# A change to a kernel

A Trainium2 kernel in raw Bass. Each change is traced through the code before it is run; then its result is given, and at the end why.

## The inputs

The reference program's inputs, by name, type and shape:

~~~text
x: float32 [64, 128, 256]
ctx_1024: float32 [64, 128, 256]
_lenS2: int32 [64]
mask_Bx1xSxS2_if1: int32 [64, 1, 128, 128]
L0_xattn_w_q: float32 [256, 256]
L0_xattn_b_q: float32 [256]
L0_xattn_w_k: float32 [256, 256]
L0_xattn_b_k: float32 [256]
L0_xattn_w_v: float32 [256, 256]
L0_xattn_b_v: float32 [256]
L0_xattn_w_o: float32 [256, 256]
L0_xattn_b_o: float32 [256]
L0_ffn_W1: float32 [1024, 256]
L0_ffn_b1: float32 [1024]
L0_ffn_W2: float32 [256, 1024]
L0_ffn_b2: float32 [256]
L1_xattn_W_q: float32 [256, 256]
L1_xattn_W_k: float32 [256, 256]
L1_xattn_W_v: float32 [256, 256]
L1_xattn_W_o: float32 [256, 256]
L1_ffn_W_base: float32 [256, 256]
L1_ffn_b_base: float32 [256]
L1_ffn_Wd1: float32 [8, 256, 64]
L1_ffn_bd1: float32 [8, 64]
L1_ffn_Wd2: float32 [8, 64, 256]
L1_ffn_bd2: float32 [8, 256]
L1_ffn_Wa_down: float32 [8, 256, 64]
L1_ffn_ba_down: float32 [8, 64]
L1_ffn_Wa_up: float32 [8, 64, 256]
L1_ffn_ba_up: float32 [8, 256]
~~~

## The kernel

This version passes the check below. Parts that the changes do not touch are left out, as marked.

~~~python
from contextlib import ExitStack
import numpy as np
import concourse.bass as bass
from concourse import mybir
F32 = mybir.dt.float32
F16 = mybir.dt.float16
BF16 = mybir.dt.bfloat16
I32 = mybir.dt.int32
U32 = mybir.dt.uint32
ALU = mybir.AluOpType
ACT = mybir.ActivationFunctionType
AX = mybir.AxisListType
RADD = bass.bass_isa.ReduceOp.add
P = 128
B = 64
D = 256
KD = D // P
H = 16
HD = D // H
F = 1024
KF = F // P
E = 8
R = 64
CB = 4
NC = 2
IB = CB * NC
ITERS = B // IB
CT = CB * P
AW = KD * R + D + 1
UNITS = 2 * IB
UH = H // 2
PAIRS = H // 2
EARLY_K = (10, 14)
LAG = 3
EPS = 1e-5
HUGE = 3e38
ROUND = 1.5 * 2.0 ** 23
SCALE = 0.25
FILL = (-4e9, -4e6)
def carry(eng, tally):
    eng.sem_inc(tally, 1)
def part_index(l, c, j, m):
    return ((2 * l + 1 - j) * NC + c) * KD + m
class Signal:
    def __init__(self, sem, per):
        self.sem, self.per = sem, per
    def prime(self, eng):
        eng.sem_inc(self.sem, self.per)
    def done(self, eng, it, n):
        if isinstance(it, int) and it * self.per + n + 1 <= 0:
            return
        eng.wait_ge(self.sem, it * self.per + (self.per + n + 1))
    def past(self, eng, it, n):
        self.done(eng, it, n - self.per)
    def slot(self, eng, it, n, slots):
        if n >= slots:
            self.done(eng, it, n - slots)
        else:
            self.past(eng, it, self.per + n - slots)
def build(nc, x, ctx_in, lens, mask, wq0, bq0, wk0, bk0, wv0, bv0, wo0, bo0, w1t, b1, w2t, b2,
          wq1, wk1, wv1, wo1, w_base, wd1, bd1, wd2, bd2, adapters, out):
    with ExitStack() as ctx:
        def sb(name, shape, dt):
            return ctx.enter_context(nc.sbuf_tensor(name, shape, dt))
        def pb(name, shape):
            return ctx.enter_context(nc.psum_tensor(name, shape, F32))
        def sem(name):
            return ctx.enter_context(nc.semaphore(name))
        wq = [sb(f"wq{l}", [P, KD, D], F32) for l in range(2)]
# ... lines 70 to 94 left out
        bound = sb("bound", [P, 2, IB, P], BF16)
        xn = [sb(f"xn{c}", [P, CB, D], F32) for c in range(NC)]
        xT = [sb(f"xT{c}", [P, KD, CT], F32) for c in range(NC)]
        stats = sb("stats", [P, IB, 6], F32)
        mv = sb("mv", [P, IB, 2], F32)
# ... lines 100 to 103 left out
        kst = sb("kst", [P, NC, 4, 2, KD, CT], F16)
        v2 = sb("v2", [P, NC, CB, PAIRS, 4, HD], F32)
        sm = sb("sm", [P, 4, UH, P], F32)
        mx = sb("mx", [P, 4, UH], F32)
        pT = sb("pT", [P, 2, UH, P], F32)
        mixed = sb("mixed", [P, 2, 4 * P], F32)
        attT = mixed[:, :, 0:2 * P]
        work = sb("work", [P, 2, 2, CT], F32)
        acc = sb("acc", [P, NC * CB * E], F32)
        lneg = sb("lneg", [1, NC * CB * E], F32)
        lmax = sb("lmax", [1, NC * CB, 8], F32)
        lidx = sb("lidx", [1, NC * CB, 8], U32)
        adapter = sb("adapter", [P, CB, AW], F32)
        dws = adapter[:, :, 0:KD * R].rearrange("p b (k r) -> p b k r", k=KD)
        ups = adapter[0:R + 2, :, KD * R:KD * R + D]
        aT = sb("aT", [R + 2, CT], F32)
        ctx_ld = sm[:, 0:2].rearrange("p s h t -> p (s h t)").rearrange("p (b d) -> p b d", d=D)
        x_ld = sm[:, 2:4].rearrange("p s h t -> p (s h t)").rearrange("p (b d) -> p b d", d=D)
        mask_ld = pT[:, 0].rearrange("p h t -> p (h t)").rearrange("p (b t) -> p b t", t=P).bitcast(I32)
        xs16 = [xT[c][:].rearrange("p k t -> p (k t)").bitcast(F16)
                .rearrange("p (s k t) -> p s k t", s=2, k=KD) for c in range(NC)]
        hh = [qst[:, 0].rearrange("p r k t -> p (r k) t"), packed[:, 0].rearrange("p a b k t -> p (a b k) t")]
        hl = [qst[:, 1].rearrange("p r k t -> p (r k) t"), packed[:, 1].rearrange("p a b k t -> p (a b k) t")]
        hd = [qst[:, c].rearrange("p r k t -> p (r k t)").bitcast(F32)
              .rearrange("p (m t) -> p m t", m=E // 2) for c in range(NC)]
        w1_ld = kst[:, 0].rearrange("p r s k t -> p (r s k t)").bitcast(F32)[:, 0:KD * F]
        w2_ld = kst[:, 1].rearrange("p r s k t -> p (r s k t)").bitcast(F32)[:, 0:KF * D]
        S = [pb(f"psS{k}", [P, 1024]) for k in range(2)]
        T = [pb(f"psT{k}", [P, 512]) for k in range(2)]
        V = pb("psV", [P, 512])
        O = pb("psO", [P, 512])
        def signal(name, per):
            return Signal(sem(name), per)
        ctxT_ready = signal("ctxT_ready", NC)
        xT_ready = signal("xT_ready", 4 * NC)
        q_ready = signal("q_ready", 2 * NC)
        k_ready = signal("k_ready", 2 * NC)
        v_ready = signal("v_ready", 2 * NC)
        scores_ready = signal("scores_ready", 2 * UNITS)
        probsT_ready = signal("probsT_ready", 4 * UNITS)
        mixed_ready = signal("mixed_ready", 2 * IB)
        oproj_ready = signal("oproj_ready", 2 * IB)
        h_ready = signal("h_ready", KF)
        ffn_ready = signal("ffn_ready", NC)
# ... lines 148 to 151 left out
        up_ready = signal("up_ready", NC)
        ctxT_copied = signal("ctxT_copied", NC)
        xT_copied = signal("xT_copied", 4 * NC)
# ... lines 155 to 161 left out
        a_relu = signal("a_relu", NC * CB)
        bound_part = signal("bound_part", 2)
        bound_ready = signal("bound_ready", 2)
# ... lines 165 to 167 left out
        qk_low = signal("qk_low", 2 * NC * 2 * KD)
        v_copied = signal("v_copied", 2 * IB)
        masked = signal("masked", 2 * UNITS)
# ... lines 171 to 180 left out
        best_loss = signal("best_loss", NC * CB)
        expert_found = signal("expert_found", NC * CB)
        y_ready = signal("y_ready", NC)
        veps_ready = signal("veps_ready", 4 * NC)
        rstd_ready = signal("rstd_ready", 4 * NC)
        bias_added = signal("bias_added", 2 * NC)
        shifted = signal("shifted", 2 * UNITS)
        STACK_K = 16 * 2 * 4 * 4
        STACK = STACK_K + 16 * 4 * 4
        GATHER = 16 * CB
        x_loaded, ctx_loaded, mask_loaded = sem("x_loaded"), sem("ctx_loaded"), sem("mask_loaded")
        stacked = [sem(f"stacked{c}") for c in range(NC)]
        gathered = sem("gathered")
        stored = [sem(f"stored{c}") for c in range(NC)]
        w_loaded, ffn_w_loaded = sem("w_loaded"), sem("ffn_w_loaded")
        wd2_loaded = sem("wd2_loaded")
        consts_set, consts_ready = sem("consts_set"), sem("consts_ready")
        zeros_set, gamma_part, gamma_sum = sem("zeros_set"), sem("gamma_part"), sem("gamma_sum")
        quant, staged_free = sem("quant"), sem("staged_free")
        dve_tally, pool_tally, sp_tally = sem("dve_tally"), sem("pool_tally"), sem("sp_tally")
        xv = x.rearrange("b s d -> s b d")
        cv = ctx_in.rearrange("b s d -> s b d")
        mv_dram = mask.rearrange("b o q k -> q (b o) k")
        outv = out.rearrange("b s d -> s b d")
        def rows(w):
            return w.rearrange("(k p) n -> p k n", p=P)
        def col(b):
            return b.rearrange("(k p) -> p k", p=P)
        def everywhere(b):
            return b.rearrange("(a n) -> a n", a=1).to_broadcast([P, D])
        WEIGHTS = [(ctx_w[:], rows(src)) for ctx_w, src in (
            (wk[0], wk0), (wv[0], wv0), (wq[0], wq0), (wo[0], wo0), (wk[1], wk1), (wv[1], wv1),
            (wq[1], wq1), (wo[1], wo1), (wb, w_base))]
        WEIGHTS += [(bqk[:, 0, 0, :], col(bq0)), (bqk[:, 0, 1, :], col(bk0)),
                    (bvb[:, 0, :], everywhere(bv0)), (bob[:], everywhere(bo0)), (b2b[:], everywhere(b2)),
# ... lines 216 to 221 left out
        N_W = len(WEIGHTS)
        N_ZEROS = 3
        block = ctx.enter_context(nc.Block())
        @block.sync
        def _(sp):
            n_ffn = 0
            for dst, src in ((w1_ld.rearrange("p (k f) -> p k f", k=KD), w1t.rearrange("(k p) f -> p k f", p=P)),
                             (w2_ld.rearrange("p (k d) -> p k d", k=KF), w2t.rearrange("(k p) d -> p k d", p=P))):
                sp.dma_start(dst, src).then_inc(ffn_w_loaded, 16)
                n_ffn += 1
            sp.wait_ge(zeros_set, N_ZEROS)
            with nc.allow_non_contiguous_dma(reason="biases, one or a few for each partition, once"):
                for dst, src in WEIGHTS:
                    sp.dma_start(dst, src).then_inc(w_loaded, 16)
            def load(b0):
                sp.dma_start(ctx_ld, cv[:, bass.ds(b0, IB), :]).then_inc(ctx_loaded, 16)
                sp.dma_start(x_ld, xv[:, bass.ds(b0, IB), :]).then_inc(x_loaded, 16)
                sp.dma_start(mask_ld, mv_dram[:, bass.ds(b0, IB), :]).then_inc(mask_loaded, 16)
            def stack(it, l, c, j):
                scores_ready.done(sp, it, UNITS * (l - 1) + 8 * c + 7)
                if j == 0:
                    if l:
                        ffn_ready.done(sp, it, 0)
                    else:
                        recon_ready.past(sp, it, NC * E - 1)
                qk_high.done(sp, it, part_index(l, c, j, KD - 1))
                qk_low.done(sp, it, part_index(l, c, j, KD - 1))
                for quad in range(4):
                    part = quad // 2 if j == 0 else quad % 2
                    src = packed[:, c, j, part].rearrange("p k t -> p (k t)")
                    for r in range(4):
                        if j == 0:
                            sp.dma_start(qst[32 * quad:32 * quad + 32, c, r].rearrange("p k t -> p (k t)"),
                                         src[32 * r:32 * r + 32]).then_inc(stacked[c], 16)
                        else:
                            for s in range(2):
                                row = 32 * quad + HD * s
                                sp.dma_start(kst[row:row + HD, c, r, s].rearrange("p k t -> p (k t)"),
                                             src[32 * r + HD * s:32 * r + HD * s + HD])\
                                    .then_inc(stacked[c], 16)
            load(0)
            for c in range(NC):
                stack(-1, 2, c, 1)
            with sp.Fori(0, ITERS) as it:
                for c in range(NC):
                    stack(it, 0, c, 0)
                for c in range(NC):
                    stack(it, 1, c, 1)
                for c in range(NC):
                    stack(it, 1, c, 0)
                mixed_ready.done(sp, it, 2 * IB - 1)
                load((it + 1) % ITERS * IB)
                for c in range(NC):
                    if c:
                        up_ready.done(sp, it, c - 1)
                    else:
                        up_ready.past(sp, it, NC - 1)
                    for b in range(CB):
                        expert_found.done(sp, it, c * CB + b)
                        carry(sp, sp_tally)
                        e = sp.value_load(lidx[0:1, c * CB + b, 0:1], min_val=0, max_val=E - 1)
                        sp.dma_start(adapter[:, b, :], adapters[bass.ds(e, 1)].rearrange("a p n -> p (a n)"))\
                            .then_inc(gathered, 16)
                for c in range(NC):
                    stack(it, 2, c, 1)
            for c in range(NC):
                sp.wait_ge(stacked[c], ITERS * 2 * STACK + STACK_K + 16)
            for loaded in (ctx_loaded, x_loaded, mask_loaded):
                sp.wait_ge(loaded, 16 * (ITERS + 1))
            sp.wait_ge(stored[0], 16 * (ITERS + 1))
            sp.wait_ge(stored[1], 16 * (ITERS + 1))
        @block.gpsimd
        def _(pool):
            for s in (veps_ready, rstd_ready, bias_added, shifted):
                s.prime(pool)
            nc.gpsimd.memset(ident[:], 0.0).then_inc(consts_set, 1)
            nc.gpsimd.memset(sel[:], 0.0).then_inc(consts_set, 1)
            nc.gpsimd.memset(ones[:], 1.0).then_inc(consts_ready, 1)
            nc.gpsimd.memset(mhalf[:], -0.5).then_inc(consts_ready, 1)
# ... lines 301 to 351 left out
        def _(act):
# ... lines 353 to 359 left out
            def store(it, c):
                y_ready.done(act, it, c)
                act.dma_start(outv[:, bass.ds(it * IB + c * CB, CB), :],
                              xr[:, c * CB:c * CB + CB, :]).then_inc(stored[c], 16)
            def copy_xT(it, s, c):
# ... lines 365 to 373 left out
                if s == 1:
                    nc.scalar.activation(xs16[c][:, 0].rearrange("p k t -> p (k t)"), S[0][:], ACT.Copy)\
                        .then_inc(xT_copied.sem, 1)
                else:
                    nc.scalar.activation(xT[c][:].rearrange("p k t -> p (k t)"), S[0][:], ACT.Copy)\
                        .then_inc(xT_copied.sem, 1)
            def high_parts(it, l, c, j):
                (k_ready if j else q_ready).done(act, it, 2 * l + c)
                if j:
                    act.wait_ge(stacked[c], (it * 2 + l) * STACK + 16)
                elif l:
                    ffn_ready.done(act, it, 1)
                src = S[0] if j else S[1]
                for m in range(KD):
                    nc.scalar.activation(packed[:, c, j, 0, m], src[:, m * CT:m * CT + CT], ACT.Identity,
                                         bias=bqk[:, l % 2, j, m:m + 1]).then_inc(qk_high.sem, 1)
            def attention(it, l):
                for t in range(UNITS + 2 + LAG):
                    if l == 0 and t in EARLY_K:
                        high_parts(it, 1, EARLY_K.index(t), 1)
                    if t >= 6 and t % 2 == 0 and (t - 6) // 2 < IB:
                        g = l * IB + (t - 6) // 2
                        mixed_ready.done(act, it, g)
                        oproj_ready.slot(act, it, g, 2)
                        nc.scalar.activation(mixed[:, g % 2], V[:], ACT.Copy).then_inc(mixed_copied.sem, 1)
                    if 2 <= t < UNITS + 2:
                        g = UNITS * l + t - 2
                        shifted.done(act, it, g)
                        nc.scalar.activation(sm[:, g % 4], sm[:, g % 4], ACT.Exp, scale=SCALE)\
                            .then_inc(exp_done.sem, 1)
                    if LAG <= t < UNITS + LAG:
                        u = t - LAG
                        g = UNITS * l + u
                        if g >= 2:
                            mixed_ready.done(act, it, g // 2 - 1)
                        else:
                            mixed_ready.past(act, it, 2 * IB - 1)
                            bound_ready.done(act, it, 0)
                        for q in range(2):
                            probsT_ready.done(act, it, 2 * g + q)
                            nc.scalar.activation(pT[:, u % 2, 4 * q:4 * q + 4].rearrange("p h t -> p (h t)"),
                                                 T[q][:], ACT.Copy).then_inc(probsT_copied.sem, 1)
            def next_keys(it):
                for c in range(NC):
                    ctxT_ready.done(act, it, NC + c)
                    v_ready.done(act, it, 2 * NC - 1)
                    nc.scalar.activation(ctxT[:, c].rearrange("p k t -> p (k t)"), S[c][:], ACT.Copy)\
                        .then_inc(ctxT_copied.sem, 1)
                for c in range(NC):
                    high_parts(it, 2, c, 1)
            next_keys(-1)
            with act.Fori(0, ITERS) as it:
                for l in range(2):
# ... lines 427 to 430 left out
                    if l == 0:
                        for c in range(NC):
                            copy_xT(it, 1, c)
                            for m in range(KF):
# ... lines 435 to 440 left out
                                nc.scalar.activation(work[:, m // 2 % 2, m % 2],
                                                     S[(m // 2 + 1) % 2][:, (m % 2) * CT:(m % 2) * CT + CT],
                                                     ACT.Relu, bias=b1s[:, m:m + 1]).then_inc(h_relu.sem, 1)
                for c in range(NC):
                    copy_xT(it, 3, c)
                    scores_ready.done(act, it, 2 * UNITS - 1)
                    for m in range(E // 2):
                        if m % 2 == 0:
                            hd_ready.done(act, it, 2 * c + m // 2)
                        nc.scalar.activation(hd[c][:, m], S[(m // 2 + 1) % 2][:, (m % 2) * CT:(m % 2) * CT + CT],
                                             ACT.Relu, bias=bd1s[:, m:m + 1]).then_inc(hd_relu.sem, 1)
                    if c == 0:
                        loss_ready.past(act, it, NC - 1)
                    for e in range(E):
                        diffed.done(act, it, (E * c + e) * KD + 1)
                        for b in range(CB):
                            blk = work[:, e % 2, :, P * b:P * b + P]
                            k = (c * CB + b) * E + e
                            nc.scalar.activation(blk, blk, ACT.Square, accum_out=acc[:, k:k + 1])\
                                .then_inc(squared.sem, 1)
                next_keys(it)
                for c in range(NC):
                    down_ready.done(act, it, c)
                    if c:
                        up_ready.done(act, it, c - 1)
                    else:
                        up_ready.past(act, it, NC - 1)
                    for b in range(CB):
                        nc.scalar.activation(aT[0:R, P * b:P * b + P], T[c][0:R, P * b:P * b + P], ACT.Relu,
                                             bias=adapter[0:R, b, AW - 1:AW]).then_inc(a_relu.sem, 1)
                for c in range(NC):
                    store(it, c)
        @block.vector
        def _(dve):
            for s in (bound_part, bound_ready, stats_done, moments, normed, qk_low, v_copied, masked,
                      max_done, recip_done, attT_ready, att_added, x_low, h_high, h_low, ffn_added,
                      diffed, loss_out, best_loss, expert_found, y_ready):
                s.prime(dve)
            for z in (wd2s, bqk, bvb):
                nc.vector.memset(z[:], 0.0).then_inc(zeros_set, 1)
            nc.vector.memset(v2[:], 0.0).then_inc(quant, 1)
            nc.vector.memset(aT[R:R + 2, :], 1.0).then_inc(consts_ready, 1)
            dve.wait_ge(ffn_w_loaded, 32)
            n = 1
# ... lines 485 to 510 left out
            dve.wait_ge(consts_ready, 7)
            def statistics(it, s, b):
                n = s * IB + b
                c = b // CB
                if s == 0:
                    src = x_ld
                    dve.wait_ge(x_loaded, it * 16 + 16)
                else:
                    src = xr
                    if s == 2:
                        ffn_added.done(dve, it, c)
                    else:
                        att_added.done(dve, it, IB * (s // 2) + b)
                moments.slot(dve, it, n, IB)
                nc.vector.bn_stats(stats[:, b], src[:, b, :]).then_inc(stats_done.sem, 1)
            def aggregate(it, s, b):
                n = s * IB + b
                stats_done.done(dve, it, n)
                normed.slot(dve, it, n, IB)
                carry(dve, dve_tally)
                nc.vector.bn_aggr(mv[:, b], stats[:, b]).then_inc(moments.sem, 1)
            def normalise(it, s, c):
                rstd_ready.done(dve, it, s * NC + c)
                xT_ready.slot(dve, it, s * NC + c, NC)
                for b in range(CB):
                    src = (x_ld if s == 0 else xr)[:, c * CB + b, :]
                    k = c * CB + b
                    nc.vector.tensor_scalar(xn[c][:, b], src, mv[:, k, 0:1], rstd[:, k:k + 1], ALU.subtract,
                                            ALU.mult).then_inc(normed.sem, 1)
            def low_parts(it, l, c, j):
                src = S[0] if j else S[1]
                for m in range(KD):
                    qk_high.done(dve, it, part_index(l, c, j, m))
                    nc.vector.scalar_tensor_tensor(out=packed[:, c, j, 1, m], in0=src[:, m * CT:m * CT + CT],
                                                   scalar=bqk[:, l % 2, j, m:m + 1], in1=packed[:, c, j, 0, m],
                                                   op0=ALU.add, op1=ALU.subtract).then_inc(qk_low.sem, 1)
            def values(it, l, c):
                v_ready.done(dve, it, 2 * l + c)
                mixed_ready.slot(dve, it, l * IB + c * CB + CB - 1, IB)
                for b in range(CB):
                    nc.vector.tensor_tensor(v2[:, c, b, :, 0:4:3, :],
                                            S[1][:, b * D:b * D + D].rearrange("p (a s d) -> p a s d", a=PAIRS, s=2),
                                            bvb[:, l].rearrange("p (a s d) -> p a s d", a=PAIRS, s=2),
                                            ALU.add).then_inc(v_copied.sem, 1)
            def attention(it, l):
                for t in range(UNITS + 10):
                    if l == 0 and t in EARLY_K:
                        low_parts(it, 1, EARLY_K.index(t), 1)
                    b1_, b2_, b3_ = t - 6, t - 9, t - 10
                    if t < UNITS:
                        g = UNITS * l + t
                        scores_ready.done(dve, it, g)
                        if g >= 4:
                            probsT_ready.done(dve, it, 2 * (g - 4) + 1)
                        elif g < 2:
                            ctxT_ready.done(dve, it, NC - 1)
                        else:
                            bias_added.done(dve, it, NC - 1)
                            normed.done(dve, it, IB - 1)
                        nc.vector.tensor_tensor(sm[:, g % 4], S[t % 2][:].rearrange("p (h t) -> p h t", t=P),
                                                bound[:, l, t // 2].unsqueeze(1).to_broadcast([P, UH, P]),
                                                ALU.min).then_inc(masked.sem, 1)
                        masked.done(dve, it, g)
                        shifted.slot(dve, it, g, 4)
                        nc.vector.reduce_max(mx[:, g % 4], sm[:, g % 4], AX.X).then_inc(max_done.sem, 1)
                    if b1_ >= 0 and b1_ % 2 == 0 and b1_ // 2 < IB:
                        g = l * IB + b1_ // 2
                        mixed_copied.done(dve, it, g)
                        den = mixed[:, g % 2, 2 * P:4 * P]
                        nc.vector.reciprocal(den, den).then_inc(recip_done.sem, 1)
                        recip_done.done(dve, it, g)
                        nc.vector.tensor_tensor(attT[:, g % 2], attT[:, g % 2], den, ALU.mult)\
                            .then_inc(attT_ready.sem, 1)
                    if b2_ >= 0 and b2_ % 2 == 0 and b2_ // 2 < IB:
                        b = b2_ // 2
                        g = l * IB + b
                        oproj_ready.done(dve, it, g)
                        if l == 0:
                            bias_added.done(dve, it, b // CB)
                        nc.vector.tensor_tensor(xr[:, b], O[:, 0:D], xr[:, b], ALU.add).then_inc(att_added.sem, 1)
                    if b3_ >= 0 and b3_ % 2 == 0 and b3_ // 2 < IB:
                        statistics(it, 2 * l + 1, b3_ // 2)
                    if t - 11 >= 0 and t % 2 == 1 and (t - 11) // 2 < IB:
                        aggregate(it, 2 * l + 1, (t - 11) // 2)
                    if t == 19:
                        normalise(it, 2 * l + 1, 0)
                normalise(it, 2 * l + 1, 1)
            for c in range(NC):
                low_parts(-1, 2, c, 1)
            with dve.Fori(0, ITERS) as it:
                for b in range(IB):
                    statistics(it, 0, b)
                for b in range(IB):
                    aggregate(it, 0, b)
                scores_ready.past(dve, it, 2 * UNITS - 1)
                masked.past(dve, it, 2 * UNITS - 1)
                dve.wait_ge(mask_loaded, it * 16 + 16)
                nc.vector.tensor_scalar(bound[:, 0], mask_ld, 0.0, HUGE, ALU.not_equal, ALU.mult)\
                    .then_inc(bound_part.sem, 1)
                for b in range(IB):
                    ins = nc.vector.tensor_scalar(bound[:, 1, b], kpos[:], lens_f[:, bass.ds(it * IB + b, 1)], HUGE, ALU.is_lt,
                                                  ALU.mult)
                ins.then_inc(bound_part.sem, 1)
                bound_part.done(dve, it, 0)
                nc.vector.tensor_scalar(bound[:, 0], bound[:, 0], FILL[0], None, ALU.add)\
                    .then_inc(bound_ready.sem, 1)
                bound_part.done(dve, it, 1)
                nc.vector.tensor_scalar(bound[:, 1], bound[:, 1], FILL[1], None, ALU.add)\
                    .then_inc(bound_ready.sem, 1)
                for l in range(2):
                    for c in range(NC):
                        values(it, l, c)
                        if c == 0:
                            for n in range(NC):
                                normalise(it, 2 * l, n)
                    for c in range(NC):
                        low_parts(it, l, c, 0)
                    attention(it, l)
                    if l == 0:
                        for c in range(NC):
                            xT_copied.done(dve, it, NC + c)
                            nc.vector.tensor_tensor(xs16[c][:, 1].rearrange("p k t -> p (k t)"), S[0][:],
                                                    xs16[c][:, 0].rearrange("p k t -> p (k t)"),
                                                    ALU.subtract).then_inc(x_low.sem, 1)
                            if c == 0:
                                scores_ready.done(dve, it, UNITS - 1)
                            else:
                                for k in range(NC):
                                    dve.wait_ge(stacked[k], (it * 2 + 1) * STACK + (STACK_K + 16))
                            for j in range(KF // 2):
                                h_relu.done(dve, it, KF * c + 2 * j + 1)
# ... lines 642 to 696 left out
        def _(pe):
            for s in (ctxT_ready, xT_ready, q_ready, k_ready, v_ready, scores_ready, probsT_ready,
                      mixed_ready, oproj_ready, h_ready, ffn_ready, hd_ready, recon_ready, loss_ready,
                      down_ready, up_ready):
                s.prime(pe)
            pe.wait_ge(w_loaded, 16 * N_W)
            pe.wait_ge(consts_ready, 7)
            pe.wait_ge(quant, 13)
            reader = {"S0": (y_ready, 0), "S1": (y_ready, 1), "T0": (a_relu, CB - 1), "T1": (a_relu, 2 * CB - 1),
                      "V": (loss_out, 1), "O": (att_added, 2 * IB - 1)}
            first = dict(reader)
            seen = set()
            def claim(it, tile, signal_, n):
                sig, m = reader[tile]
                if tile in seen:
                    sig.done(pe, it, m)
                else:
                    sig.past(pe, it, m)
                seen.add(tile)
                reader[tile] = (signal_, n)
            def flip(it, dst, src, last):
                for k in range(KD):
                    for b in range(CB):
                        ins = nc.tensor.transpose(dst[:, k * CT + b * P:k * CT + b * P + P],
                                                  src[:, b, k * P:k * P + P], ident[:])
                ins.then_inc(last.sem, 1)
            def transpose_x(it, s, c):
                claim(it, "S0", *((x_low, c) if s == 1 else (xT_copied, s * NC + c)))
                normed.done(pe, it, s * IB + c * CB + CB - 1)
                flip(it, S[0], xn[c], xT_ready)
            def project(dst, w, src, last):
                for m in range(KD):
                    for k in range(KD):
                        ins = nc.tensor.matmul(dst[:, m * CT:m * CT + CT], w[:, k, m * P:m * P + P], src[:, k],
                                               start=(k == 0), stop=(k == KD - 1))
                ins.then_inc(last.sem, 1)
            def project_k(it, l, c):
                claim(it, "S0", qk_low, part_index(l, c, 1, KD - 1))
                project(S[0], wk[l % 2], ctxT[:, c], k_ready)
            def next_keys(it):
                pe.wait_ge(ctx_loaded, it * 16 + 32)
                for c in range(NC):
                    claim(it, f"S{c}", ctxT_copied, NC + c)
                    flip(it, S[c], ctx_ld[:, c * CB:c * CB + CB], ctxT_ready)
                for c in range(NC):
                    ctxT_copied.done(pe, it, NC + c)
                    project_k(it, 2, c)
            def attention(it, l):
                def scores(u):
                    g = UNITS * l + u
                    b, c = u // 2, u // 8
                    claim(it, f"S{u % 2}", masked, g)
                    if u % 8 == 0:
                        pe.wait_ge(stacked[c], (it * 2 + l + 1) * STACK + 16)
                    t0 = (b % CB) * P
                    for a in range(4):
                        ins = nc.tensor.matmul(
                            S[u % 2][:, a * 2 * P:a * 2 * P + 2 * P], qst[:, c, a, u % 2, t0:t0 + P],
                            kst[:, c, a, :, u % 2, t0:t0 + P], start=True, stop=True)
                    ins.then_inc(scores_ready.sem, 1)
                def transposes(u):
                    g = UNITS * l + u
                    exp_done.done(pe, it, g)
                    for q in range(2):
                        claim(it, f"T{q}", probsT_copied, 2 * g + q)
                        for h in range(4):
                            ins = nc.tensor.transpose(T[q][:, h * P:h * P + P], sm[:, g % 4, 4 * q + h], ident[:])
                        ins.then_inc(probsT_ready.sem, 1)
                def mix(u):
                    g = UNITS * l + u
                    b, half = u // 2, u % 2
                    c = b // CB
                    if half == 0:
                        claim(it, "V", mixed_copied, l * IB + b)
                        v_copied.done(pe, it, l * IB + b)
                    probsT_copied.done(pe, it, 2 * g + 1)
                    for part in range(2):
                        for s in range(2):
                            for a in range(4):
                                pair = 4 * half + a
                                w = v2[:, c, b % CB, pair, 2 * s:2 * s + 2] if part == 0 else sel[:, s]
                                if part == 0:
                                    w = w.rearrange("p s d -> p (s d)")
                                ins = nc.tensor.matmul(
                                    V[32 * a:32 * a + 32, (2 * part + half) * P:(2 * part + half) * P + P], w,
                                    pT[:, half, 2 * a + s], start=(s == 0), stop=(s == 1))
                    if half:
                        ins.then_inc(mixed_ready.sem, 1)
                def output(b):
                    g = l * IB + b
                    claim(it, "O", att_added, g)
                    attT_ready.done(pe, it, g)
                    for k in range(KD):
                        ins = nc.tensor.matmul(O[:, 0:D], attT[:, g % 2, k * P:k * P + P], wo[l][:, k],
                                               start=(k == 0), stop=(k == KD - 1))
                    ins.then_inc(oproj_ready.sem, 1)
                for t in range(UNITS + LAG + 5):
                    if l == 0 and t in EARLY_K:
                        project_k(it, 1, EARLY_K.index(t))
                    if t < UNITS:
                        scores(t)
                    if LAG <= t < UNITS + LAG:
                        transposes(t - LAG)
                    if LAG + 1 <= t < UNITS + LAG + 1:
                        mix(t - LAG - 1)
                    if t >= 8 and t % 2 == 0 and (t - 8) // 2 < IB:
                        output((t - 8) // 2)
            next_keys(-1)
            qk_low.done(pe, -1, part_index(2, NC - 1, 1, KD - 1))
            ctxT_copied.done(pe, -1, 2 * NC - 1)
            reader.update(first)
            seen.clear()
            with pe.Fori(0, ITERS) as it:
                for l in range(2):
                    for c in range(NC):
                        if l == 0:
                            ctxT_copied.done(pe, it, c)
                        claim(it, "S1", v_copied, l * IB + c * CB + CB - 1)
                        for b in range(CB):
                            for k in range(KD):
                                ins = nc.tensor.matmul(S[1][:, b * D:b * D + D], ctxT[:, c, k, b * P:b * P + P],
                                                       wv[l][:, k], start=(k == 0), stop=(k == KD - 1))
                        ins.then_inc(v_ready.sem, 1)
                    for c in range(NC):
                        transpose_x(it, 2 * l, c)
                        claim(it, "S1", qk_low, part_index(l, c, 0, KD - 1))
                        xT_copied.done(pe, it, 2 * l * NC + c)
                        project(S[1], wq[l], xT[c], q_ready)
                    attention(it, l)
                    if l == 0:
                        for c in range(NC):
                            transpose_x(it, 1, c)
                            x_low.done(pe, it, c)
                            for j in range(KF // 2):
                                claim(it, f"S{(j + 1) % 2}", h_relu, KF * c + 2 * j + 1)
                                for m in range(2):
                                    f0 = (2 * j + m) * P
                                    for n in range(2 * KD):
                                        k, part = n // 2, n % 2
                                        ins = nc.tensor.matmul(S[(j + 1) % 2][:, m * CT:m * CT + CT],
                                                               w1q[:, k, f0:f0 + P], xs16[c][:, part, k],
                                                               start=(n == 0), stop=(n == 2 * KD - 1))
                                ins.then_inc(h_ready.sem, 1)
                        for c in range(NC):
                            claim(it, "S1", ffn_added, c)
                            h_low.done(pe, it, 4 * c + 3)
                            for b in range(CB):
                                for n in range(2 * KF):
                                    k, part = n // 2, (hh, hl)[n % 2][c]
                                    ins = nc.tensor.matmul(S[1][:, b * D:b * D + D], part[:, k, b * P:b * P + P],
                                                           w2q[:, k], start=(n == 0), stop=(n == 2 * KF - 1))
                            ins.then_inc(ffn_ready.sem, 1)
                for c in range(NC):
                    transpose_x(it, 3, c)
                    xT_copied.done(pe, it, 3 * NC + c)
                    for j in range(2):
                        claim(it, f"S{(j + 1) % 2}", hd_relu, 4 * c + 2 * j + 1)
                        for m in range(2):
                            e0 = 2 * (2 * j + m)
                            for k in range(KD):
                                ins = nc.tensor.matmul(S[(j + 1) % 2][:, m * CT:m * CT + CT],
                                                       wd1s[:, k, e0:e0 + 2].rearrange("p e r -> p (e r)"),
                                                       xT[c][:, k], start=(k == 0), stop=(k == KD - 1))
                        ins.then_inc(hd_ready.sem, 1)
                    for e in range(E):
                        claim(it, f"S{(e + 1) % 2}", diffed, (E * c + e) * KD + 1)
                        hd_relu.done(pe, it, 4 * c + e // 2)
                        for m in range(KD):
                            ins = nc.tensor.matmul(S[(e + 1) % 2][:, m * CT:m * CT + CT],
                                                   wd2s[:, e, m * P:m * P + P], hd[c][:, e // 2],
                                                   start=True, stop=True)
                        ins.then_inc(recon_ready.sem, 1)
                    claim(it, "V", loss_out, c)
                    squared.done(pe, it, CB * E * (c + 1) - 1)
                    nc.tensor.matmul(V[0:1, 0:CB * E], ones[:], acc[:, CB * E * c:CB * E * c + CB * E],
                                     start=True, stop=True).then_inc(loss_ready.sem, 1)
                next_keys(it)
                for c in range(NC):
                    pe.wait_ge(gathered, (it * NC + c + 1) * GATHER)
                    claim(it, f"T{c}", a_relu, c * CB + CB - 1)
                    for b in range(CB):
                        for k in range(KD):
                            ins = nc.tensor.matmul(T[c][0:R, b * P:b * P + P], dws[:, b, k], xT[c][:, k, b * P:b * P + P],
                                                   start=(k == 0), stop=(k == KD - 1))
                    ins.then_inc(down_ready.sem, 1)
                    claim(it, f"S{c}", y_ready, c)
                    for b in range(CB):
                        for k in range(KD):
                            nc.tensor.matmul(S[c][:, b * D:b * D + D], xT[c][:, k, b * P:b * P + P], wb[:, k],
                                             start=(k == 0), stop=False)
                        a_relu.done(pe, it, c * CB + b)
                        ins = nc.tensor.matmul(S[c][:, b * D:b * D + D], aT[:, b * P:b * P + P], ups[:, b],
                                               start=False, stop=True)
                    ins.then_inc(up_ready.sem, 1)
            assert reader == first, reader
_ARGS = [
    ("x", "x"), ("ctx", "ctx_1024"), ("lens", "_lenS2"), ("mask", "mask_Bx1xSxS2_if1"),
    ("wq0", "L0_xattn_w_q"), ("bq0", "L0_xattn_b_q"), ("wk0", "L0_xattn_w_k"), ("bk0", "L0_xattn_b_k"),
    ("wv0", "L0_xattn_w_v"), ("bv0", "L0_xattn_b_v"), ("wo0", "L0_xattn_w_o"), ("bo0", "L0_xattn_b_o"),
    ("w1t", "L0_ffn_W1"), ("b1", "L0_ffn_b1"), ("w2t", "L0_ffn_W2"), ("b2", "L0_ffn_b2"),
    ("wq1", "L1_xattn_W_q"), ("wk1", "L1_xattn_W_k"), ("wv1", "L1_xattn_W_v"), ("wo1", "L1_xattn_W_o"),
    ("w_base", "L1_ffn_W_base"), ("wd1", "L1_ffn_Wd1"), ("bd1", "L1_ffn_bd1"),
    ("wd2", "L1_ffn_Wd2"), ("bd2", "L1_ffn_bd2"),
]
_TRANSPOSED = {"w1t", "w2t", "wq1", "wk1", "wv1", "wo1"}
def lay_out_adapters(wa_down, wa_up, ba_up, b_base, ba_down):
    a = np.zeros((E, P, AW), np.float32)
    for k in range(KD):
        a[:, :, k * R:k * R + R] = wa_down[:, k * P:k * P + P, :]
    a[:, 0:R, KD * R:KD * R + D] = wa_up
    a[:, R, KD * R:KD * R + D] = ba_up
    a[:, R + 1, KD * R:KD * R + D] = b_base
    a[:, 0:R, AW - 1] = ba_down
    return a
def kernel(**inputs):
    import concourse.bacc as bacc
    from concourse.bass_utils import run_bass_kernel_spmd
    nc = bacc.Bacc("TRN2", target_bir_lowering=False, num_devices=1)
    arrays, args = {}, []
    for name, key in _ARGS:
# ... lines 917 to 919 left out
        args.append(nc.dram_tensor(f"in_{name}", a.shape, mybir.dt.from_np(a.dtype), kind="ExternalInput").ap())
# ... lines 921 to 923 left out
    args.append(nc.dram_tensor("in_adapters", a.shape, F32, kind="ExternalInput").ap())
    y = nc.dram_tensor("out_y", (B, P, D), F32, kind="ExternalOutput").ap()
# ... lines 926 to 930 left out
~~~

## The check

Each version is built for the chip and then run in the instruction-level simulator with its race detector on. The run must end, and the outputs must be finite and agree with the reference within bounds. A version can fail by a data race, a semaphore race, a deadlock, NaN or inf, wrong values, a read of memory that it has not written, or a refusal by the build. The simulator fills memory that was never written with NaN and refuses most reads of bytes that still belong to an earlier tile. The race detector takes semaphore waits and drains, with what follows from them, as order. Queue order serves between TensorE's matmuls and transposes, except in the row-tile case below; on another engine it does not order a compute instruction's write after an earlier compute instruction's read, whatever the distance. It also counts as data races, when nothing orders them, two engines on one PSUM bank and 32-partition quadrant, reads included; two matmuls from different row tiles of one tiling mode into one bank and quadrant; and two Pool instructions in which different Q7 cores both read or both write the same 16 partitions, the cores being counted from each operand's start partition. A wait on an engine's compute instruction covers its earlier compute instructions. Most reads of SBUF or PSUM bytes last written under another tensor's name are refused, padding included.

## Change 1, to the kernel above

~~~diff
--- before.py
+++ after.py
@@ -113,10 +113,12 @@
         lneg = sb("lneg", [1, NC * CB * E], F32)
         lmax = sb("lmax", [1, NC * CB, 8], F32)
         lidx = sb("lidx", [1, NC * CB, 8], U32)
-        adapter = sb("adapter", [P, CB, AW], F32)
-        dws = adapter[:, :, 0:KD * R].rearrange("p b (k r) -> p b k r", k=KD)
-        ups = adapter[0:R + 2, :, KD * R:KD * R + D]
+        adapter0 = sb("adapter0", [P, CB, AW], F32)
         aT = sb("aT", [R + 2, CT], F32)
+        pT1 = pT[:, 1].rearrange("p h t -> p (h t)")
+        mixed_all = mixed[:].rearrange("p s t -> p (s t)")
+        adapter = [[adapter0[:, b] for b in range(CB)],
+                   [pT1[:, 0:AW], pT1[:, AW:2 * AW], mixed_all[:, 0:AW], mixed_all[:, AW:2 * AW]]]
         ctx_ld = sm[:, 0:2].rearrange("p s h t -> p (s h t)").rearrange("p (b d) -> p b d", d=D)
         x_ld = sm[:, 2:4].rearrange("p s h t -> p (s h t)").rearrange("p (b d) -> p b d", d=D)
         mask_ld = pT[:, 0].rearrange("p h t -> p (h t)").rearrange("p (b t) -> p b t", t=P).bitcast(I32)
@@ -190,7 +192,7 @@
         GATHER = 16 * CB
         x_loaded, ctx_loaded, mask_loaded = sem("x_loaded"), sem("ctx_loaded"), sem("mask_loaded")
         stacked = [sem(f"stacked{c}") for c in range(NC)]
-        gathered = sem("gathered")
+        gathered = [sem(f"gathered{c}") for c in range(NC)]
         stored = [sem(f"stored{c}") for c in range(NC)]
         w_loaded, ffn_w_loaded = sem("w_loaded"), sem("ffn_w_loaded")
         wd2_loaded = sem("wd2_loaded")
@@ -260,32 +262,28 @@
                                              src[32 * r + HD * s:32 * r + HD * s + HD])\
                                     .then_inc(stacked[c], 16)
             load(0)
-            for c in range(NC):
-                stack(-1, 2, c, 1)
+            stack(-1, 2, 0, 1)
             with sp.Fori(0, ITERS) as it:
-                for c in range(NC):
-                    stack(it, 0, c, 0)
+                stack(it, 0, 0, 0)
+                stack(it, 0, 1, 1)
+                stack(it, 0, 1, 0)
                 for c in range(NC):
                     stack(it, 1, c, 1)
                 for c in range(NC):
                     stack(it, 1, c, 0)
                 mixed_ready.done(sp, it, 2 * IB - 1)
                 load((it + 1) % ITERS * IB)
-                for c in range(NC):
-                    if c:
-                        up_ready.done(sp, it, c - 1)
-                    else:
-                        up_ready.past(sp, it, NC - 1)
+                oproj_ready.done(sp, it, 2 * IB - 1)
+                up_ready.past(sp, it, NC - 1)
+                for c in range(NC):
                     for b in range(CB):
                         expert_found.done(sp, it, c * CB + b)
                         carry(sp, sp_tally)
                         e = sp.value_load(lidx[0:1, c * CB + b, 0:1], min_val=0, max_val=E - 1)
-                        sp.dma_start(adapter[:, b, :], adapters[bass.ds(e, 1)].rearrange("a p n -> p (a n)"))\
-                            .then_inc(gathered, 16)
-                for c in range(NC):
-                    stack(it, 2, c, 1)
-            for c in range(NC):
-                sp.wait_ge(stacked[c], ITERS * 2 * STACK + STACK_K + 16)
+                        sp.dma_start(adapter[c][b], adapters[bass.ds(e, 1)].rearrange("a p n -> p (a n)"))\
+                            .then_inc(gathered[c], 16)
+                stack(it, 2, 0, 1)
+            sp.wait_ge(stacked[0], ITERS * 2 * STACK + (STACK_K + 16))
             for loaded in (ctx_loaded, x_loaded, mask_loaded):
                 sp.wait_ge(loaded, 16 * (ITERS + 1))
             sp.wait_ge(stored[0], 16 * (ITERS + 1))
@@ -467,7 +465,7 @@
                         up_ready.past(act, it, NC - 1)
                     for b in range(CB):
                         nc.scalar.activation(aT[0:R, P * b:P * b + P], T[c][0:R, P * b:P * b + P], ACT.Relu,
-                                             bias=adapter[0:R, b, AW - 1:AW]).then_inc(a_relu.sem, 1)
+                                             bias=adapter[c][b][0:R, AW - 1:AW]).then_inc(a_relu.sem, 1)
                 for c in range(NC):
                     store(it, c)
         @block.vector
@@ -595,13 +593,7 @@
                     if t == 19:
                         normalise(it, 2 * l + 1, 0)
                 normalise(it, 2 * l + 1, 1)
-            for c in range(NC):
-                low_parts(-1, 2, c, 1)
-            with dve.Fori(0, ITERS) as it:
-                for b in range(IB):
-                    statistics(it, 0, b)
-                for b in range(IB):
-                    aggregate(it, 0, b)
+            def bounds(it):
                 scores_ready.past(dve, it, 2 * UNITS - 1)
                 masked.past(dve, it, 2 * UNITS - 1)
                 dve.wait_ge(mask_loaded, it * 16 + 16)
@@ -617,14 +609,22 @@
                 bound_part.done(dve, it, 1)
                 nc.vector.tensor_scalar(bound[:, 1], bound[:, 1], FILL[1], None, ALU.add)\
                     .then_inc(bound_ready.sem, 1)
+            for c in range(NC):
+                low_parts(-1, 2, c, 1)
+            with dve.Fori(0, ITERS) as it:
+                for c in range(NC):
+                    for b in range(CB):
+                        statistics(it, 0, c * CB + b)
+                    for b in range(CB):
+                        aggregate(it, 0, c * CB + b)
                 for l in range(2):
                     for c in range(NC):
-                        values(it, l, c)
-                        if c == 0:
-                            for n in range(NC):
-                                normalise(it, 2 * l, n)
+                        normalise(it, 2 * l, c)
                     for c in range(NC):
                         low_parts(it, l, c, 0)
+                        values(it, l, c)
+                    if l == 0:
+                        bounds(it)
                     attention(it, l)
                     if l == 0:
                         for c in range(NC):
@@ -809,6 +809,10 @@
             with pe.Fori(0, ITERS) as it:
                 for l in range(2):
                     for c in range(NC):
+                        transpose_x(it, 2 * l, c)
+                        claim(it, "S1", qk_low, part_index(l, c, 0, KD - 1))
+                        xT_copied.done(pe, it, 2 * l * NC + c)
+                        project(S[1], wq[l], xT[c], q_ready)
                         if l == 0:
                             ctxT_copied.done(pe, it, c)
                         claim(it, "S1", v_copied, l * IB + c * CB + CB - 1)
@@ -817,11 +821,6 @@
                                 ins = nc.tensor.matmul(S[1][:, b * D:b * D + D], ctxT[:, c, k, b * P:b * P + P],
                                                        wv[l][:, k], start=(k == 0), stop=(k == KD - 1))
                         ins.then_inc(v_ready.sem, 1)
-                    for c in range(NC):
-                        transpose_x(it, 2 * l, c)
-                        claim(it, "S1", qk_low, part_index(l, c, 0, KD - 1))
-                        xT_copied.done(pe, it, 2 * l * NC + c)
-                        project(S[1], wq[l], xT[c], q_ready)
                     attention(it, l)
                     if l == 0:
                         for c in range(NC):
@@ -872,11 +871,11 @@
                                      start=True, stop=True).then_inc(loss_ready.sem, 1)
                 next_keys(it)
                 for c in range(NC):
-                    pe.wait_ge(gathered, (it * NC + c + 1) * GATHER)
+                    pe.wait_ge(gathered[c], it * GATHER + GATHER)
                     claim(it, f"T{c}", a_relu, c * CB + CB - 1)
                     for b in range(CB):
                         for k in range(KD):
-                            ins = nc.tensor.matmul(T[c][0:R, b * P:b * P + P], dws[:, b, k], xT[c][:, k, b * P:b * P + P],
+                            ins = nc.tensor.matmul(T[c][0:R, b * P:b * P + P], adapter[c][b][:, k * R:k * R + R], xT[c][:, k, b * P:b * P + P],
                                                    start=(k == 0), stop=(k == KD - 1))
                     ins.then_inc(down_ready.sem, 1)
                     claim(it, f"S{c}", y_ready, c)
@@ -885,7 +884,7 @@
                             nc.tensor.matmul(S[c][:, b * D:b * D + D], xT[c][:, k, b * P:b * P + P], wb[:, k],
                                              start=(k == 0), stop=False)
                         a_relu.done(pe, it, c * CB + b)
-                        ins = nc.tensor.matmul(S[c][:, b * D:b * D + D], aT[:, b * P:b * P + P], ups[:, b],
+                        ins = nc.tensor.matmul(S[c][:, b * D:b * D + D], aT[:, b * P:b * P + P], adapter[c][b][0:R + 2, KD * R:KD * R + D],
                                                start=False, stop=True)
                     ins.then_inc(up_ready.sem, 1)
             assert reader == first, reader
~~~

### Trace

1. The diff, in its order.
- Buffers: `adapter` gives way to `adapter0` for c=0; c=1 gets views of `pT[:, 1]` and `mixed`.
- `gathered` becomes two semaphores.
- Sync: K stacking for c=1 moves to the start of each trip; gathers wait `oproj_ready` and one `up_ready.past`; the final wait covers only `stacked[0]`.
- ScalarE: the bias operand becomes `adapter[c][b]`.
- VectorE: mask bounds become `bounds(it)`, called after `low_parts` and `values`; statistics go per c; `normalise` comes first.
- TensorE: transpose and Q projection precede V, per c.
- TensorE: `gathered[c]` waits and new adapter operands.

2. Adapter views. AW = 2*64 + 256 + 1 = 385, and two take 770 of the 1024 fp32 columns in `pT1` and in `mixed_all`. The views keep the names `pT` and `mixed`, all 128 partitions are written by the DMA, and the operands are sliced as before, so bounds and legality hold. Space shrinks or stays.

3. Does a gather overwrite live `pT[:, 1]` or `mixed`? `pT` is last read by `mix`, closed by `mixed_ready.done(sp, it, 2 * IB - 1)`. `mixed` is read by `output`, closed by `oproj_ready.done(sp, it, 2 * IB - 1)`; VectorE's earlier reads precede `attT_ready`, which TensorE awaited. Both close.

4. Does the next trip overwrite c=1 adapters early? ScalarE's first `pT[:, 1]` write (g=1) waits `bound_ready.done(act, it, 0)`. The S0/S1 claims on TensorE wait for `y_ready` of the previous trip. For `mixed`, `mixed_ready.done(act, it, 0)` is an increment of a TensorE instruction later than all the up matmuls, so it covers them; the bias reads lie behind `a_relu`, which TensorE awaited. That increment also precedes any conflicting `mixed` write. For `pT[:, 1]`, ScalarE waits `probsT_ready`, likewise a later TensorE instruction. Closed.

5. `gathered[c]`: trip 0 needs 64, trip 7 needs 512, with four DMAs of 16 per trip and no priming, as the old total also had none. The next trip's gathers wait `up_ready.past(sp, it, NC - 1)`, after TensorE passed both waits. No early fill.

6. `stacked[1]`. STACK_K = 512, STACK = 768. Old order: K in the prologue, then Q, K, Q, K. New order per trip: K, Q, K, Q. For trip 0, layer 0, TensorE asks 768+16; K+Q gives 768, with the 16 of a priming that is not printed but is in the constants of the passing code. Layer 1 asks 1536+16. VectorE asks (2it+1)*768+528 before `hh[1]`, met after K, Q, K. ScalarE's layer-2 key wait asks (2it+2)*768+16, met by the fourth stack. In the last trip no trailing K of c=1 exists, and TensorE's wait sees all increments.

7. Waits inside `stack(it, 0, 1, 1)`. `scores_ready.done(sp, it, -16 + 15)` is index -1, the last scores of the previous trip, so `kst[:, 1]` is free. `part_index(0, 1, 1, 1)` = 3, equal to the old 19 less 16 per trip. `packed[:, 1, 1]` is held until then, since ScalarE's layer-1 `high_parts` waits `stacked[1]`. Closed.

8. Can the new TensorE order lock? Trip 0: transpose c0 in S0, Q0 in S1, V0 claims S1 on `qk_low`, then transpose c1, Q1 claims S1 on `v_copied` 3, V1. VectorE does `normalise` c0 and c1, then low Q0, values0, low Q1, values1, which matches. ScalarE's layer head and `copy_xT` are partly left out; four lines before `if l == 0` leave room for copy and high parts in one loop plus attention, and no guess beyond that is made. `normalise` for c1 needs only `xT_ready` of an earlier stage. No cycle in the printed lines.

9. Per-c statistics: `n = s * IB + b` still rises 0..7 for `stats_done` and `moments`. `bn_aggr` waits `stats_done.done(dve, it, n)`. Counts are unchanged.

10. Moved bounds. `bounds` writes `bound[:, 0]` last by an in-place `tensor_scalar` that increments `bound_ready`, then `bound_part.done(dve, it, 1)`, then the same for `bound[:, 1]`. Next on VectorE is attention t=0: `scores_ready.done(dve, it, 0)`, `ctxT_ready.done(dve, it, NC - 1)`, then `tensor_tensor` reading `bound[:, 0, 0]`. Is that read ordered after the write?

11. In the old order, `low_parts` and `values` came after the bounds. `scores_ready` 0 came behind `stacked[0]`, which came behind `qk_low`, a VectorE increment later than the bounds, so the wait covered them. Now `qk_low` and `v_copied` come before `bounds`. TensorE's scores(0) waits on neither `bound_ready` nor anything after it. `ctxT_ready` is older still. `bound_part` 1 is incremented by the instruction just before the in-place write, so it does not cover it.

12. So for g=0 nothing printed waits on `bound_ready` index 0 on VectorE; only ScalarE does. From g=1 on, `masked.done(dve, it, 0)` covers the bounds. The Trainium skill states, for VectorE, that the pipeline drain does not make a same-engine read-after-write safe without a semaphore, though it reports that one intervening op removed the stale read on silicon. Here one op, on `bound[:, 1]`, intervenes. The kernel itself puts a wait between such pairs at greater distance: `stats_done` before `bn_aggr`, `att_added` before `bn_stats`. The read is left open on every trip.

13. Other effects of the move: the `mask_ld` read still precedes ScalarE's `pT[:, 0]` write through `bound_ready.done(act, it, 0)`, and `masked.past` guards the overwrite of `bound`. Both hold.

14. The weighing: adapter aliasing, counts and queue order close. The one open place is the g=0 read of `bound[:, 0, 0]` after its unawaited VectorE write, present on every schedule. The forecast is a data race; what remains doubtful is whether the detector counts this pair with one instruction between.

Verdict before the run: it fails with a data race (chance of passing: 32 in 100).

### Result

The version failed with a data race.

~~~text
RaceCondition: Single-core race (core 0)
READ(bound) without proper synchronization with prior op WRITE(bound) which is DVE instruction #69, but this READ is only synchronized with DVE instructions through #68.
Prior Instruction I-2995 : DVE TensorScalarPtr wait:S[bound_part]>=R[DVE_tmp_2992] out=[dt.bfloat16@bound_set:[[2048, 128], [1, 1024]]] in=[dt.bfloat16@bound_set:[[2048, 128], [1, 1024]], -4000000000] op0=AluOpType.add reverse0=False op1=AluOpType.bypass reverse1=False apply_transpose=False is_tensor_scalar_addr=False is_scalar_tensor_tensor=False is_tensor_tensor_scan=False negate_second_output=False  update:S[bound_ready]++1
Current Instruction I-3012 : DVE TensorTensor wait:S[ctxT_ready]>=R[DVE_tmp_3009] out=[dt.float32@sm_set:[[4096, 128], [1, 1024]]] in=[dt.float32@psS0_set:[[1024, 128], [1, 1024]], dt.bfloat16@bound_set:[[2048, 128], [0, 8], [1, 128]]] op=AluOpType.min  update:S[masked]++1
~~~

## Trying a fix

Steps 10 to 12 found this. DVE #69 is the `FILL[0]` add into `bound[:, 0]` that increments `bound_ready`; the `masked` read is ordered only through #68. The moved `bounds(it)` needs a `bound_ready` wait before `attention`; index 1 covers both layers' bounds.

~~~diff
--- before.py
+++ after.py
@@ -610,4 +610,5 @@
                 nc.vector.tensor_scalar(bound[:, 1], bound[:, 1], FILL[1], None, ALU.add)\
                     .then_inc(bound_ready.sem, 1)
+                bound_ready.done(dve, it, 1)
             for c in range(NC):
                 low_parts(-1, 2, c, 1)
~~~

`bound_ready` is primed with 2 and gains 2 per trip, so index 1 asks for `2 * it + 4`, reached by the two adds just issued on VectorE. The wait needs no other engine, so it adds no cycle, no increment and no space. It orders both halves of `bound` before every attention read. What remains is a later fault that this race hid, in the aliased adapters or the `stacked[1]` order; the printed waits appear to close both. Chance of passing: 85 in 100.

The patched version passed the check.

The pass confirms that the missing `bound_ready` wait was the fault, and the patch cures it; the patched version was not run on a chip. Index 1 waits for the `bound[:, 1]` add too, where the t=0 read needs only index 0, a little more order than needed. No part of the change is given up, and the printed code shows no other place to mend.

## Why change 1 failed

The message's rule: a VectorE read of bytes an earlier VectorE instruction wrote needs a wait reaching that write, or an explicit drain between them. Before the change, `scores_ready` 0, through `stacked[0]` and `qk_low`, covered both adds.

Chip harm is unclear. The Trainium skill's VectorE page measured stale reads between consecutive dependent ops; one intervening op, as here, removed them. It reports that AWS's compiler treats such a read as needing a semaphore.

The trace in hindsight. Steps 10 to 12 decided it, and they hold.

Step 8 is false where it says "`normalise` for c1 needs only `xT_ready` of an earlier stage": it first does `rstd_ready.done(dve, it, s * NC + c)`. The code that raises that signal is not printed, and step 8's reading of ScalarE's layer head is a guess.

The recounted 64, 512, 768, -1, 3 and 770 hold.

The result settles step 14's doubt: one intervening VectorE instruction does not satisfy the detector. The patched version's pass also supports, in the simulator, the closures of the adapter aliasing, `stacked[1]` and TensorE order.

To carry over. When a block of VectorE writes is moved later on its queue, list the waits before each reader and check whether the VectorE increments behind them now come before the moved writes. A read that was covered only through another engine's signal then needs its own wait or an explicit drain.
